# Extra filler matmuls on the tensor engine at the end of the product loop

A Trainium2 kernel in raw Bass, reviewed for correctness before it was run.

## The reference

~~~python
import numpy as np
import jax
import jax.numpy as jnp
def _softmax(x, axis=-1):
    return jax.nn.softmax(x, axis=axis)
def _gelu(x):
    return jax.nn.gelu(x, approximate=True)
def _silu(x):
    return jax.nn.silu(x)
def _sigmoid(x):
    return jax.nn.sigmoid(x)
def _layernorm(x, axis=-1, eps=1e-05):
    m = jnp.mean(x, axis=axis, keepdims=True)
    v = jnp.var(x, axis=axis, keepdims=True)
    return (x - m) / jnp.sqrt(v + eps)
def _scatter_add(tgt, idx, src, axis=0):
    return tgt.at[idx].add(src)
def _segment_sum(src, seg, n):
    return jax.ops.segment_sum(src, seg, n)
kernel_name = 'mk_adaln_ffn_d1_seqx_r4_611d1b'
def setup_inputs(seed: int=0):
    np.random.seed(seed)
    _w = jnp.asarray
    def _rec_inputs():
        import jax
        import jax.numpy as jnp
        _rk = jax.random.key(seed)
        x = -7.109e-05 + 0.9999 * jax.random.normal(jax.random.fold_in(_rk, 1), (64, 64, 1024), jnp.float32)
        _lenS = 64 - jax.random.randint(jax.random.fold_in(_rk, 7), (64,), 0, max(1, 64 // 4) + 1, jnp.int32)
        _lenS2 = 64 - jax.random.randint(jax.random.fold_in(_rk, 8), (64,), 0, max(1, 64 // 4) + 1, jnp.int32)
        itok_B_0_15 = jax.random.randint(jax.random.fold_in(_rk, 11), (64,), 0, 16, jnp.int32)
        return (x, itok_B_0_15)
    x, itok_B_0_15 = _rec_inputs()
    def _L0_cond_setup():
        import jax, jax.numpy as jnp
        import numpy as np
        NUM_CONDITIONS = 16
        IN_CH = 64
        OUT_CH = 64
        B = 64
        T = 1024
        key = jax.random.key(seed)
        k_x, k_w, k_c = jax.random.split(key, 3)
        x = jax.random.normal(k_x, (B, IN_CH, T), dtype=jnp.float32)
        bound = float(np.sqrt(6.0 / IN_CH))
        weights = jax.random.uniform(k_w, (NUM_CONDITIONS, IN_CH, OUT_CH), dtype=jnp.float32, minval=-bound, maxval=bound)
        condition = jax.random.randint(k_c, (B,), 0, NUM_CONDITIONS, dtype=jnp.int64)
        return {'x': x, 'weights': weights, 'condition': condition}
    _L0_cond_all = _L0_cond_setup()
    _L0_cond_in = {k: v for k, v in _L0_cond_all.items() if k in ('weights',)}
    del _L0_cond_all
    def _L0_ffn_setup():
        import jax, jax.numpy as jnp
        import numpy as np
        TOP_K = 2
        key = jax.random.key(seed)
        k0, k1, k2 = jax.random.split(key, 3)
        B, S, D, H, E = (4, 512, 1024, 1024, 8)
        sc = 1.0 / np.sqrt(D).astype(np.float32)
        x = jax.random.normal(k0, (B, S, D), dtype=jnp.float32)
        W_gate = jax.random.normal(k1, (D, E), dtype=jnp.float32) * sc
        b_gate = jnp.zeros((E,), dtype=jnp.float32)
        W_e = jax.random.normal(k2, (E, D, H), dtype=jnp.float32) * sc
        b_e = jnp.zeros((E, H), dtype=jnp.float32)
        return {'x': x, 'W_gate': W_gate, 'b_gate': b_gate, 'W_e': W_e, 'b_e': b_e}
    _L0_ffn_all = _L0_ffn_setup()
    _L0_ffn_in = {k: v for k, v in _L0_ffn_all.items() if k in ('W_gate', 'b_gate', 'W_e', 'b_e')}
    del _L0_ffn_all
    return {'x': x, 'itok_B_0_15': itok_B_0_15, 'L0_cond_weights': _L0_cond_in['weights'], 'L0_ffn_W_gate': _L0_ffn_in['W_gate'], 'L0_ffn_b_gate': _L0_ffn_in['b_gate'], 'L0_ffn_W_e': _L0_ffn_in['W_e'], 'L0_ffn_b_e': _L0_ffn_in['b_e']}
def reference(x, itok_B_0_15, L0_cond_weights, L0_ffn_W_gate, L0_ffn_b_gate, L0_ffn_W_e, L0_ffn_b_e):
    import jax
    import jax.numpy as jnp
    def _L0_cond_ref(x, weights, condition):
        import jax, jax.numpy as jnp
        import numpy as np
        NUM_CONDITIONS = 16
        IN_CH = 64
        OUT_CH = 64
        B = 64
        T = 1024
        W = weights[condition]
        return jnp.einsum('bct,bcd->bdt', x, W)
    def _L0_ffn_ref(x, W_gate, b_gate, W_e, b_e):
        import jax, jax.numpy as jnp
        import numpy as np
        TOP_K = 2
        logits = x @ W_gate + b_gate
        _, top_idx = jax.lax.top_k(logits, TOP_K)
        y_all = jax.nn.relu(jnp.einsum('bsd,edh->bseh', x, W_e) + b_e)
        y = jnp.take_along_axis(y_all, top_idx[..., None], axis=2)
        return y.mean(axis=2)
    x = x + _L0_ffn_ref(_L0_cond_ref(x, L0_cond_weights, itok_B_0_15), L0_ffn_W_gate, L0_ffn_b_gate, L0_ffn_W_e, L0_ffn_b_e)
    return x
_drawn_inputs = setup_inputs
def setup_inputs(seed=0):
    import zlib
    import numpy as np
    out = dict(_drawn_inputs(seed))
    spreads = {'L0_ffn_b_gate': (0.0, 0.1), 'L0_ffn_b_e': (0.0, 0.1)}
    factors = {}
    for name, (base, spread) in spreads.items():
        noise = np.random.default_rng([zlib.crc32(name.encode()), seed]).standard_normal(out[name].shape)
        drawn = base * np.exp(spread * noise) if base else spread * noise
        out[name] = jnp.asarray(drawn.astype(out[name].dtype))
    for name, factor in factors.items():
        out[name] = (out[name] * factor).astype(out[name].dtype)
    return out
~~~

## The kernel before

This version passed the check below.

Parts that the change does not touch are left out, as marked.

~~~python
from contextlib import ExitStack
import numpy as np
import concourse.bass as bass
from concourse import mybir
from concourse.alu_op_type import AluOpType as ALU
P = 128
F32, F32R, BF16 = mybir.dt.float32, mybir.dt.float32r, mybir.dt.bfloat16
I32, U32, F16 = mybir.dt.int32, mybir.dt.uint32, mybir.dt.float16
ACTF = mybir.ActivationFunctionType
AX = mybir.AxisListType
BANK = 512
class Chain:
    def __init__(self, eng, sem):
        self.eng, self.sem, self.n = eng, sem, 0
    def __call__(self, ins):
        self.n += 1
        ins.then_inc(self.sem, 1)
        self.eng.wait_ge(self.sem, self.n)
def build(nc, x, itok, cond_w, gate_w, gate_b, exp_w, exp_b, out, y_dram, table):
    B, C, D = x.shape
    NCOND = cond_w.shape[0]
    E, _, H = exp_w.shape
    TOK = B * C
    PAIR = P // C
    KD = D // P
    NH = H // BANK
    NTILE = TOK // P
    G = 4
    NG = NTILE // G
    EARLY = 7
    FIRST = 3
    TPE = TOK // P
    NT = 2 * TOK // P + E - 1 + EARLY
    NL = NT + 7
    COLS = E * TPE
    Q = 4
    R = P // Q
    DQ = D // Q
    NB = D // R
    WARM = 40
    LAND = 16 * E
    RUN = G * P
    W = P // 2
    KR = RUN // W
    RAW = 4
    HALF = RAW * H
    SURE = 2 * TOK // P
    OS = 4
    x_rows = x.rearrange("b c t -> (b c) t")
    y_parts = y_dram.rearrange("n (q c) -> (n q) c", q=Q)
    slots_by = table.rearrange("(c i a) o -> i c (a o)", a=Q, i=R)
    slots_all = table.rearrange("(i b w) o -> i b (w o)", i=R, w=P)
    zeros_at = table.rearrange("(p c) o -> p (c o)", p=P)
    w_rows = exp_w.rearrange("e (k p) h -> (e k p) h", p=P)
    with ExitStack() as ctx:
        def sb(name, shape, dt=F32):
            return ctx.enter_context(nc.sbuf_tensor(name, shape, dt))
        def pb(name, shape, dt=F32):
            return ctx.enter_context(nc.psum_tensor(name, shape, dt))
        def sem(name):
            return ctx.enter_context(nc.semaphore(name))
        with ExitStack() as lent:
            def lend(name, shape, dt=F32):
                return lent.enter_context(nc.sbuf_tensor(name, shape, dt))
            lend("w_hi_0", [P, 2 * HALF])
            turned = lend("turned", [P, 2, NB, P])
        w_hi = sb("w_hi", [P, 4 * HALF], F32R)
        with ExitStack() as lent:
            lend("w_lo_0", [P, 2 * HALF])
            wgb = lend("wgb", [P, NB, R])
            wgc = lend("wgc", [R, NB, E])
            LT = lend("LT", [P, P])
            ident = lend("ident", [P, P])
            more_x = lend("more_x", [P, G, D])
            from_q = lend("from_q", [P, EARLY, Q], U32)
            spread = lend("spread", [P, P])
            counts = lend("counts", [P, P])
            counts_h = lend("counts_h", [P, P], F16)
            place_hot = lend("place_hot", [P, 2 * Q, W], F16)
            run_hot = lend("run_hot", [P, 2 * Q, E, KR], F16)
            lists = lend("lists", [E * KR, 2, W], U32)
            list_high = lend("list_high", [E * KR, W])
            reach = lend("reach", [P, 2 * Q, KR + 1])
            reach_at = lend("reach_at", [P, KR + 1])
            o_first = more_x[:, 1:1 + FIRST, :]
        w_lo = sb("w_lo", [P, 4 * HALF], F32R)
        ys = sb("ys", [P, G, D])
        raw = sb("raw", [P, RAW, H])
        rows = sb("rows", [P, G, D])
        a_hi = sb("a_hi", [P, 2, D], F32R)
        a_lo = sb("a_lo", [P, 2, D], F32R)
        bias = sb("bias", [P, 2 * H])
        idx_all = sb("idx_all", [P, Q, COLS], U32)
        idx_row = sb("idx_row", [P, COLS], U32)
        idx_g = sb("idx_g", [P, 2, Q], U32)
        idx_s = sb("idx_s", [P, OS], U32)
        first = sb("first", [P, EARLY, Q], U32)
        first_f = sb("first_f", [P, EARLY])
        parted = sb("parted", [P, Q, Q])
        quarter = sb("quarter", [P, Q])
        first_to = sb("first_to", [P, EARLY], U32)
        behind = sb("behind", [P, EARLY])
        part_q = sb("part_q", [P, 1])
        empty_to = sb("empty_to", [P, 1])
        tile_e = sb("tile_e", [1, NL], I32)
        tile_s = sb("tile_s", [1, NL], I32)
        tile_c = sb("tile_c", [1, NL], I32)
        tiles_n = sb("tiles_n", [1, 1], I32)
        stack = sb("stack", [P, Q * E])
        toks_i = sb("toks_i", [P, Q * G], I32)
        toks = sb("toks", [P, Q * G])
        starts = sb("starts", [1, NG, E], I32)
        mask = sb("mask", [P, Q, E], BF16)
        short_i = sb("short_i", [P, 1], I32)
        skip = sb("skip", [P, 1])
        warm = sb("warm", [1, 2])
        o_sb = [rows[:, 2, :], rows[:, 3, :], ys[:, 2, :], ys[:, 3, :]]
        cw = raw[:, 3, :].rearrange("p (n c) -> p n c", n=NCOND)
        bd = raw[:, 2, 0:G * P].rearrange("p (g c) -> p g c", g=G)
        ones_f = raw[:, 2, G * P:G * P + P]
        before = raw[:, 2, G * P + P:G * P + P + P // 2].bitcast(BF16)
        ones = raw[:, 2, G * P + P + P // 2:G * P + 2 * P].bitcast(BF16)
        spare = bias[:, 0:COLS]
        count_i = bias[:, COLS:COLS + P].bitcast(I32)
        zero = bias[0:1, H:2 * H]
        chunk = [raw[:, 0, :], raw[:, 1, :], bias[:, 0:H], bias[:, H:2 * H]]
        fetched = [raw[:, 0, :], raw[:, 1, :]]
        early_t = bias[:, H:2 * H]
        taken = [G * P + 2 * P]
        def small(n):
            at = taken[0]
            taken[0] += n
            assert taken[0] <= H
            return raw[:, 2, at:at + n]
        rev = small(E)
        rev_i = small(E).bitcast(I32)
        top = small(Q)
        w12 = small(2 * Q).rearrange("p (r s) -> p r s", r=2)
        place = small(2 * Q).rearrange("p (r s) -> p r s", r=2)
        low = small(Q).bitcast(F16)
        high = small(2 * Q)
        high_hot = small(2 * Q * KR).rearrange("p (c k) -> p c k", k=KR)
        so_far = small(E)[0:1]
        cnt_f = small(E)[0:1]
        cnt_i = small(E)[0:1].bitcast(I32)
        ntile_i = small(E)[0:1].bitcast(I32)
        ntile = small(E)[0:1]
        prefix = small(4 * E)[0:1].rearrange("p (r e) -> p r e", r=2)
        jump = small(E)[0:1]
        less = small(Q * E)[0:1].rearrange("p (a e) -> p a e", e=E)
        gb = small(Q * E)[0:1]
        words = idx_all[:, :, :].rearrange("p a c -> p (a c)").bitcast(F32)
        used = [0]
        def word(n, parts=P):
            at = used[0]
            used[0] += n
            return words[0:parts, at:at + n]
        sorted8 = word(Q * E).rearrange("p (g e) -> p g e", g=Q)
        each_e = word(E)
        found8 = word(Q * E).bitcast(U32).rearrange("p (g e) -> p g e", g=Q)
        oh = word(2 * Q * E).rearrange("p (r g e) -> p r g e", r=2, g=Q)
        picked = word(2 * Q * E).rearrange("p (r g e) -> p r g e", r=2, g=Q)
        ge_at = words[0:1, used[0]:used[0] + NL * (E - 1)]
        cond = word(B, parts=1).bitcast(I32)
        ge = ge_at.rearrange("p (t e) -> p t e", t=NL)
        assert used[0] - B + NL * (E - 1) <= COLS * Q
        lines = idx_row[:, :].bitcast(F32)
        sums = lines[0:1, 0:2 * NL].rearrange("p (r t) -> p r t", r=2)
        it_f = lines[0:1, 2 * NL:3 * NL]
        it_i = lines[0:1, 0:NL].bitcast(I32)
        halves = ge_at[:, 0:NL]
        assert 3 * NL <= COLS
        psO = [pb(f"psO{i}", [P, D]) for i in range(2)]
        psG = pb("psG", [P, BANK])
        psR = pb("psR", [P, BANK])
        ranks_at, sums_at = slice(0, Q * E), slice(2 * Q * E, 3 * Q * E)
        psX = pb("psX", [P, BANK])
        psL = pb("psL", [P, BANK])
        total_at, from_at = slice(Q * E, Q * E + E), slice(0, Q)
        s_xin = [sem(f"s_xin{i}") for i in range(2 * G)]
        s_xout = [sem(f"s_xout{i}") for i in range(G)]
        s_yout = [sem(f"s_yout{i}") for i in range(G)]
        s_raw0 = [sem(f"s_raw0{i}") for i in range(RAW)]
        s_raw = [sem(f"s_raw{i}") for i in range(RAW)]
        s_copy = [sem(f"s_copy{i}") for i in range(2)]
        s_sc = [sem(f"s_sc{i}") for i in range(NG)]
        s_first = [sem(f"s_first{i}") for i in range(EARLY)]
        s_yx = [sem(f"s_yx{i}") for i in range(2)]
        s_from = sem("s_from")
        s_run, s_fill2, s_list = sem("s_run"), sem("s_fill2"), sem("s_list")
        s_yg = [sem(f"s_yg{i}") for i in range(2)]
        s_cond, s_cw, s_cw2, s_gw, s_gr, s_gb = sem("s_cond"), sem("s_cw"), sem("s_cw2"), sem("s_gw"), sem("s_gr"), sem("s_gb")
        s_fill, s_spare, s_const, s_clr, s_dve = sem("s_fill"), sem("s_spare"), sem("s_const"), sem("s_clr"), sem("s_dve")
        s_bd0, s_bd, s_y, s_yc, s_turn = sem("s_bd0"), sem("s_bd"), sem("s_y"), sem("s_yc"), sem("s_turn")
        s_wg, s_g, s_LT, s_u = sem("s_wg"), sem("s_g"), sem("s_LT"), sem("s_u")
        s_mask, s_rank, s_rr, s_sched = sem("s_mask"), sem("s_rank"), sem("s_rr"), sem("s_sched")
        s_hi, s_split, s_bias = sem("s_hi"), sem("s_split"), sem("s_bias")
        s_to, s_pad, s_same = sem("s_to"), sem("s_pad"), sem("s_same")
        s_zt, s_ahi, s_alo, s_mm = sem("s_zt"), sem("s_ahi"), sem("s_alo"), sem("s_mm")
        s_bo, s_out, s_add = sem("s_bo"), sem("s_out"), sem("s_add")
        s_tab, s_idx, s_ixg, s_ixs, s_sp, s_step = (
            sem("s_tab"), sem("s_idx"), sem("s_ixg"), sem("s_ixs"), sem("s_sp"), sem("s_step"))
        CHUNK_AT = [1, 3, 6, 9, 12, 15, 18, 21]
        STORES = range(NTILE - G, NTILE)
        left = range(0, NTILE - G, 2)
        SPLITS = {5: 0, 7: 1, 10: 2, 13: 3, 16: 4, 19: 5, 23: 6, 26: 7}
        GATE = {G * g + 5: g for g in range(NG - 1)}
        GATE2 = {G * g + 6: g for g in range(NG - 1)}
        UNSTACK = {G * g + 7: g for g in range(NG - 1)}
        RANKS = {G * g + 9: g for g in range(NG - 2)}
        FILL = {G * g + 11: g for g in range(NG - 2)}
        LIST = {G * g + 12: g for g in range(NG - 3)}
        READS = {G * t + 15: t for t in range(G)}
        FROM = {G * t + 19: t for t in range(G)}
        HIGH = G * G * P
        X = 2 * G
        def x_at(s):
            return rows[:, s, :] if s < G else more_x[:, s - G, :]
        def tile(i, c):
            return i * 4 + c, i * 2 + c // 2, c % 4
        def turns(t):
            n, half, m = t
            return half - (2 if m % 2 else 3)
        def out_of(t):
            n, half, m = t
            return o_first[:, n, :] if isinstance(n, int) and n < FIRST else o_sb[m]
        def guard(eng):
            n = eng.value_load(tiles_n[0:1, 0:1], min_val=SURE, max_val=NT)
            def there(t, do):
                with eng.If(n > t):
                    do()
            return there
        def always(t, do):
            do()
        with nc.Block() as block:
            @block.sync
            def _(sp):
                def load(n):
                    sp.dma_start(x_at(n % X), x_rows[n * P:(n + 1) * P, :]).then_inc(s_xin[n % X], 16)
                def store(n):
                    sp.wait_ge(s_xin[n % X], n // X * 16 + 16)
                    sp.dma_start(out[n * P:(n + 1) * P, :], x_at(n % X)).then_inc(s_xout[n % G], 16)
                def read_first(t):
                    sp.wait_ge(s_sc[t], LAND)
                    for q in range(Q):
                        sp.dma_start(first[q * R:(q + 1) * R, t, :], slots_by[:, t, :]).then_inc(s_first[t], 16)
                at = [sp.alloc_register(f"start{e}") for e in range(E)]
                def table_out(g):
                    sp.wait_ge(s_list, g + 1)
                    if g:
                        sp.wait_ge(s_sc[g - 1], LAND)
                    else:
                        sp.wait_ge(s_fill, 16)
                    sp.load(at, starts[0:1, g, :])
                    for e in range(E):
                        to = sp.snap(at[e], min_val=0, max_val=E * TOK - RUN)
                        sp.dma_start(table[bass.ds(to, RUN), :].rearrange("(k w) o -> k (w o)", k=KR),
                                     lists[e * KR:(e + 1) * KR, g % 2, :]).then_inc(s_sc[g], 16)
                def load_bias(e):
                    sp.dma_start(bias[:, bass.ds((e % 2) * H, H)],
                                 exp_b[bass.ds(e, 1), :].rearrange("o h -> (o h)").partition_broadcast(P)
                                 ).then_inc(s_bias, 16)
                def load_chunk(e, k):
                    sp.dma_start(raw[:, k % RAW, :], w_rows[bass.ds(e * D + k * P, P), :]).then_inc(s_raw[k % RAW], 16)
                def copy(c):
                    if c >= 2:
                        sp.wait_ge(s_copy[c % 2], c // 2 * 16)
                    at = slice(left[c] * P, (left[c] + 2) * P)
                    sp.dma_start(out[at, :].rearrange("(o r) d -> r o d", o=2),
# ... lines 270 to 273 left out
                for a in range(Q):
                    sp.dma_start(gb[:, a * E:(a + 1) * E], gate_b.rearrange("(o e) -> o e", o=1)).then_inc(s_gb, 16)
                for n in range(NTILE):
                    if n in STORES:
                        store(n)
                    elif n + X < NTILE:
                        sp.wait_ge(s_y, n + 1)
                        load(n + X)
                    if n in LIST:
                        table_out(LIST[n])
                    if n in READS:
                        read_first(READS[n])
                sp.wait_ge(s_y, NTILE - 2)
                copy(0)
                copy(1)
# ... lines 289 to 307 left out
                sp.wait_ge(s_sched, 1)
                sp.wait_ge(s_bd, NTILE * PAIR)
                for k in range(KD):
                    if k >= RAW:
# ... lines 312 to 325 left out
            def _(pool):
                own = Chain(pool, s_clr)
                own(nc.gpsimd.memset(ident[:, :], 0.0))
                nc.gpsimd.memset(ones, 1.0)
                own(nc.gpsimd.memset(ones_f, 1.0))
                nc.gpsimd.affine_select(out=ident[:, :], in_=ident[:, :], compare_op=ALU.not_equal, fill=1.0,
# ... lines 332 to 411 left out
                load_first(5)
                load_first(6)
                early(0)
                load_first(7)
                early(1)
                early(2)
                early(3)
                early(4)
                pool.wait_ge(s_pad, 16)
                scatter_early(0)
                early(5)
                scatter_early(1)
                early(6)
                scatter_early(2)
                pool.wait_ge(s_y, NTILE - G)
                pool.wait_ge(s_idx, 1)
                gather(tile(0, EARLY))
                gather(tile(0, EARLY + 1))
                scatter_early(3)
                regather(tile(0, 9))
                scatter_early(4)
                regather(tile(0, 10))
                scatter_early(5)
                regather(tile(0, 11))
                scatter_early(6)
                pool.wait_ge(s_idx, 2)
                scatter(tile(0, 7))
                with pool.Fori(2, (SURE - 4) // 4, 1) as i:
                    for c in range(4):
                        regather(tile(i, c + 4))
                        scatter(tile(i, c))
                there = guard(pool)
                with pool.Fori((SURE - 4) // 4, (NT + 3) // 4, 1) as i:
                    for c in range(4):
                        there(i * 4 + c, lambda: (there(i * 4 + c + 4, lambda: regather(tile(i, c + 4))),
                                                  scatter(tile(i, c))))
            @block.tensor
            def _(pe):
                def product(n, j):
                    pe.wait_ge(s_xin[j], (n - j) * (16 // X) + 16)
                    pe.wait_ge(s_bd, n * PAIR + PAIR)
                    if not (isinstance(n, int) and n < 2):
                        pe.wait_ge(s_yc, n - 1)
                    for h in range(D // BANK):
                        last = nc.tensor.matmul(psO[j % 2][:, h * BANK:(h + 1) * BANK], bd[:, j % G, :],
                                                x_at(j)[:, h * BANK:(h + 1) * BANK], start=True, stop=True)
                    last.then_inc(s_y, 1)
                def gate(g, odd, half):
                    if half == 0:
                        if not (isinstance(g, int) and g == 0):
                            pe.wait_ge(s_LT, g)
                        pe.wait_ge(s_turn, g * G + G)
                    for b in range(half * (NB // 2), (half + 1) * (NB // 2)):
                        j = b % Q
                        last = nc.tensor.matmul(psG[j * R:(j + 1) * R, 0:P], wgb[:, b, :], turned[:, odd, b, :],
                                                start=(b < Q), stop=(b >= NB - Q), skip_group_check=True,
                                                tile_position=(0, j * R))
                    if half:
                        last.then_inc(s_g, 1)
                def fill(g):
                    pe.wait_ge(s_run, g + 1)
                    if g:
                        pe.wait_ge(s_list, g)
                    for c in range(2 * Q):
                        last = nc.tensor.matmul(psL[0:E * KR, 0:W], run_hot[:, c, :, :].rearrange("p e k -> p (e k)"),
                                                place_hot[:, c, :], start=(c == 0), stop=(c == 2 * Q - 1))
                    last.then_inc(s_fill2, 1)
                def unstack(g):
                    pe.wait_ge(s_LT, g + 1)
                    if not (isinstance(g, int) and g == 0):
                        pe.wait_ge(s_rr, g)
                    nc.tensor.matmul(psR[:, sums_at], LT[:, :], stack[:, :], start=True, stop=False)
                    nc.tensor.matmul(psR[:, sums_at], ones_f[0:1, :], gb, start=False, stop=True).then_inc(s_u, 1)
                def ranks(g):
                    pe.wait_ge(s_mask, g + 1)
                    for a in range(Q - 1):
                        nc.tensor.matmul(psR[:, (a + 1) * E:Q * E].rearrange("p (a e) -> p a e", e=E), ones,
                                         mask[:, a:a + 1, :].to_broadcast([P, Q - 1 - a, E]), start=(a == 0),
                                         stop=False, skip_group_check=True)
                    nc.tensor.matmul(psR[:, ranks_at], before, mask[:, :, :].rearrange("p a e -> p (a e)"),
                                     start=False, stop=True, skip_group_check=True)
                    for a in range(Q):
                        last = nc.tensor.matmul(psR[:, total_at], ones, mask[:, a, :], start=(a == 0), stop=(a == Q - 1))
                    last.then_inc(s_rank, 1)
                def products(t, ps, e, slot, ks=range(KD), hooks={}):
                    n, half, m = t
                    p = m % 2
                    for k in ks:
                        if k in hooks:
                            hooks[k]()
                        if k == RAW:
                            pe.wait_ge(s_split, (e + 1) * KD)
                        for a, ws in ((a_hi, (w_hi, w_lo)), (a_lo, (w_hi,))):
                            for w in ws:
                                for h in range(NH):
                                    last = nc.tensor.matmul(
                                        ps[:, h * BANK:(h + 1) * BANK], a[:, p, k * P:(k + 1) * P],
                                        w[:, bass.ds(slot + (k * H + h * BANK), BANK)],
                                        start=(k == 0 and a is a_hi and w is w_hi),
                                        stop=(k == KD - 1 and a is a_lo))
                    if ks[-1] == KD - 1:
                        last.then_inc(s_mm, 1)
                def early_products(t, ks=range(KD), hooks={}):
                    if ks[0] == 0:
                        pe.wait_ge(s_alo, t + 1)
                        pe.wait_ge(s_split, RAW)
                        if t >= 2:
                            pe.wait_ge(s_bo, t - 1)
                        else:
                            pe.wait_ge(s_yc, NTILE - 1 + t)
                    products(tile(0, t), psO[t % 2], 0, 0, ks, hooks)
                def all_products(t):
                    n, half, m = t
                    e = pe.value_load(tile_e[0:1, bass.ds(n, 1)], min_val=0, max_val=E - 1)
                    slot = pe.snap((e % 2) * (2 * HALF))
                    pe.wait_ge(s_alo, n + 1)
                    pe.wait_ge(s_split, e * KD + RAW)
                    pe.wait_ge(s_bo, n - 1)
                    products(t, psO[m % 2], e, slot)
                pe.wait_ge(s_const, 1)
                for _ in range(WARM):
                    nc.tensor.matmul(psO[0][:, 0:P], ones, before, start=True, stop=True)
                for n in range(NTILE):
                    product(n, n % X)
                    if n == G - 1:
                        pe.wait_ge(s_gw, 16 * Q)
                        pe.wait_ge(s_same, 1)
                        nc.tensor.matmul(psX[:, 0:NB * E], spread[0:R, :], wgc[:, :, :].rearrange("p b e -> p (b e)"),
                                         start=True, stop=True).then_inc(s_gr, 1)
                    if n == G + 1:
                        pe.wait_ge(s_wg, 1)
                        pe.wait_ge(s_gb, 16 * Q)
                    if n in GATE2:
                        gate(GATE2[n], GATE2[n] % 2, 1)
                    if n in UNSTACK:
                        unstack(UNSTACK[n])
                    if n in RANKS:
                        ranks(RANKS[n])
                    if n in GATE:
                        gate(GATE[n], GATE[n] % 2, 0)
                    if n in FILL:
                        fill(FILL[n])
                early_products(0, hooks={3: lambda: ranks(NG - 2), 4: lambda: gate(NG - 1, 1, 0),
                                         5: lambda: gate(NG - 1, 1, 1), 7: lambda: unstack(NG - 1)})
                early_products(1, hooks={0: lambda: fill(NG - 2), 2: lambda: ranks(NG - 1), 7: lambda: fill(NG - 1)})
                early_products(2)
                early_products(3)
                early_products(4)
                early_products(5)
                early_products(6)
                pe.wait_ge(s_sched, 1)
                all_products(tile(0, EARLY))
                with pe.Fori(2, SURE // 4, 1) as i:
                    for c in range(4):
                        all_products(tile(i, c))
                there = guard(pe)
                with pe.Fori(SURE // 4, (NT + 3) // 4, 1) as i:
                    for c in range(4):
                        there(i * 4 + c, lambda: all_products(tile(i, c)))
            @block.scalar
            def _(act):
                act.dma_start(cw[0:C, :, :], cond_w.rearrange("n c d -> c n d")).then_inc(s_cw, 16)
                act.wait_ge(s_bd0, 1)
                nc.scalar.activation(warm[:, :], warm[:, :], ACTF.Relu)
                act.wait_ge(s_cond, 16)
                regs = [act.alloc_register(f"cond{i}") for i in range(G * PAIR)]
                def conditions(g):
                    act.load(regs, cond[0:1, g * (G * PAIR):(g + 1) * (G * PAIR)])
                def diagonal(s):
                    for i in range(PAIR):
                        c = act.snap(regs[s * PAIR + i], min_val=0, max_val=NCOND - 1)
                        at = slice(C * i, C * (i + 1))
                        nc.scalar.copy(bd[at, s, C * i:C * (i + 1)],
                                       cw[at, bass.ds(c, 1), :].rearrange("p o c -> p (o c)")).then_inc(s_bd, 1)
                def y_out(n):
                    s = n % G
                    act.wait_ge(s_y, n + 1)
                    if n >= G:
                        act.wait_ge(s_yout[s], n // G * 16)
                        act.wait_ge(s_turn, n - G + 1)
                    nc.scalar.copy(ys[:, s, :].rearrange("p (q k j) -> p q k j", q=Q, k=KD),
                                   psO[n % 2][:, :].rearrange("p (k q j) -> p q k j", q=Q, k=KD)).then_inc(s_yc, 1)
                    act.wait_ge(s_yc, n + 1)
                    act.dma_start(y_dram[1 + n * P:1 + (n + 1) * P, :], ys[:, s, :]).then_inc(s_yout[s], 16)
                def logits_out(g):
                    act.wait_ge(s_g, g + 1)
                    if g:
                        act.wait_ge(s_u, g)
                    nc.scalar.copy(LT[:, :], psG[:, 0:P]).then_inc(s_LT, 1)
                def split_first(k):
                    act.wait_ge(s_raw0[k % RAW], (k // RAW + 1) * 16)
                    nc.scalar.copy(w_hi[:, k * H:(k + 1) * H], chunk[k % RAW]).then_inc(s_hi, 1)
                def split_hi(h):
                    for k in range(RAW):
                        at = ((h + 2) % 4) * HALF + k * H
                        act.wait_ge(s_raw[k], h * 16 + 16)
                        nc.scalar.copy(w_hi[:, bass.ds(at, H)], raw[:, k, :]).then_inc(s_hi, 1)
                def relu(t):
                    n, half, m = t
                    act.wait_ge(s_bo, n + 1)
                    nc.scalar.activation(out_of(t), out_of(t), ACTF.Relu, scale=0.5).then_inc(s_out, 1)
                def early_hi(t):
                    act.wait_ge(s_zt, t + 1)
                    if t >= 2:
                        act.wait_ge(s_mm, t - 1)
                    nc.scalar.copy(a_hi[:, t % 2, :], early_t).then_inc(s_ahi, 1)
                def parts(t):
                    n, half, m = t
                    act.wait_ge(s_zt, n + 1)
                    act.wait_ge(s_mm, n - 1)
                    nc.scalar.copy(a_hi[:, m % 2, :], ys[:, m % 2, :]).then_inc(s_ahi, 1)
                conditions(0)
                act.wait_ge(s_cw, 16)
                nc.scalar.copy(cw[C:P, :, :], cw[0:C, :, :]).then_inc(s_cw2, 1)
                act.wait_ge(s_cw2, 1)
                act.wait_ge(s_bd0, 2)
                for s in range(G):
                    diagonal(s)
                for n in range(NTILE):
                    if n % G == 0 and n < NTILE - G:
                        conditions(n // G + 1)
                    y_out(n)
                    if n < NTILE - G:
                        diagonal(n % G)
                    if n in SPLITS:
                        split_first(SPLITS[n])
                    if n in GATE2:
                        logits_out(GATE2[n])
                    if n == NTILE - 4:
                        early_hi(0)
                early_hi(1)
                logits_out(NG - 1)
                relu(tile(0, 0))
                early_hi(2)
                relu(tile(0, 1))
                early_hi(3)
                early_hi(4)
                relu(tile(0, 2))
                for g in range(NG):
                    act.wait_ge(s_sc[g], LAND)
                act.wait_ge(s_yout[0], 16 * NG)
                act.wait_ge(s_turn, NTILE)
                for q in range(Q):
                    act.dma_start(ys[q * R:(q + 1) * R, 0, :].rearrange("p (b w) -> p b w", w=P).bitcast(U32),
                                  slots_all).then_inc(s_tab, 16)
                relu(tile(0, 3))
                early_hi(5)
                relu(tile(0, 4))
                early_hi(6)
                relu(tile(0, 5))
                reg = act.alloc_register("split_a")
                act.reg_mov(reg, 0)
                def split_to(target):
                    with act.While(lambda: act.snap(reg) < target):
                        split_hi(act.snap(reg))
                        act.reg_add(reg, reg, 1)
                def needed(n):
                    e = act.value_load(tile_e[0:1, bass.ds(n, 1)], min_val=0, max_val=E - 1)
                    split_to(act.snap(e * 2))
                def ahead(n):
                    to = act.value_load(tile_s[0:1, bass.ds(n, 1)], min_val=0, max_val=2 * E)
                    with act.If(act.snap(reg) < to):
                        split_hi(act.snap(reg))
                        act.reg_add(reg, reg, 1)
                def step(i, c, run):
                    v = i * 4 + c
                    run(v - 1, lambda: (run(v, lambda: parts(tile(i, c))),
                                        needed(v - 1), relu(tile(i, c - 1)),
                                        run(v, lambda: ahead(v))))
                act.wait_ge(s_sched, 1)
                parts(tile(0, EARLY))
                ahead(EARLY)
                relu(tile(0, EARLY - 1))
                step(2, 0, always)
                with act.Fori(2, SURE // 4 - 1, 1) as i:
                    for c in range(4):
                        step(i, c + 1, always)
                there = guard(act)
                with act.Fori(SURE // 4 - 1, (NT + 4) // 4, 1) as i:
                    for c in range(4):
                        step(i, c + 1, there)
                split_to(2 * (E - 1))
            @block.vector
            def _(dve):
                own = Chain(dve, s_dve)
                V = nc.vector
# ... lines 698 to 732 left out
                def gate_blocks():
                    dve.wait_ge(s_gr, 1)
                    for a in range(Q):
                        at = slice(a * R, (a + 1) * R)
                        own(V.tensor_copy(wgb[at, :, a * E:(a + 1) * E],
                                          psX[at, 0:NB * E].rearrange("p (b e) -> p b e", e=E)))
                    dve.sem_inc(s_wg, 1)
                def split_first(k):
# ... lines 741 to 763 left out
                def slots(g):
# ... lines 765 to 778 left out
                    shape = [P, 2 * Q, W]
                    own(V.tensor_tensor(place_hot[:, :, :], counts_h[:, 0:W].unsqueeze(1).to_broadcast(shape),
                                        low.unsqueeze(2).to_broadcast(shape), ALU.is_equal))
                    own(V.tensor_tensor(high_hot, reach[:, :, 0:KR], reach[:, :, 1:KR + 1], ALU.subtract))
# ... lines 783 to 806 left out
                def schedule():
# ... lines 808 to 822 left out
                    SH = [1, NL, E - 1]
# ... lines 824 to 878 left out
                def parts(t):
# ... lines 880 to 882 left out
                    V.tensor_tensor(a_lo[:, p, :], ys[:, p, :], a_hi[:, p, :], ALU.subtract).then_inc(s_alo, 1)
                for n in range(NTILE):
                    if n == G:
                        gate_blocks()
                    if n == NTILE - 3:
                        early_lo(0)
                    if n in UNSTACK:
# ... lines 890 to 897 left out
                    if n in SPLITS:
                        split_first(SPLITS[n])
                    if n == NTILE - 4:
                        turn_early(0)
                list_out(NG - 3)
# ... lines 903 to 992 left out
_INS = ["x", "itok_B_0_15", "L0_cond_weights", "L0_ffn_W_gate", "L0_ffn_b_gate", "L0_ffn_W_e", "L0_ffn_b_e"]
def kernel(**inputs):
# ... lines 995 to 1000 left out
    for name in _INS:
# ... lines 1002 to 1005 left out
        aps.append(nc.dram_tensor(f"in_{name}", a.shape, _mybir.dt.from_np(a.dtype), kind="ExternalInput").ap())
# ... lines 1007 to 1009 left out
    out = nc.dram_tensor("out", (tokens + P, features), F32, kind="ExternalOutput").ap()
    y_dram = nc.dram_tensor("y_rows", (tokens + P, features), F32).ap()
    table = nc.dram_tensor("slot_table", (experts * tokens, 1), U32).ap()
# ... lines 1013 to 1016 left out
~~~

## The change

The tensor engine has little to do between the last conditional product and the first expert products, and its clock gate can fall back to half rate there. The change issues `KEEP = 9` full-width 16-bit matmuls in the last trip of the product loop so that the array stays busy. They use operands already on chip: `ones` as weights and a flat 512-column view of `place_hot` as the moving side. Their results go to `psX`, a bank whose contents are no longer needed, so nothing downstream changes.

~~~diff
--- before.py
+++ after.py
@@ -37,8 +37,9 @@
     R = P // Q
     DQ = D // Q
     NB = D // R
     WARM = 40
+    KEEP = 9
     LAND = 16 * E
     RUN = G * P
     W = P // 2
     KR = RUN // W
@@ -125,8 +126,9 @@
         zero = bias[0:1, H:2 * H]
         chunk = [raw[:, 0, :], raw[:, 1, :], bias[:, 0:H], bias[:, H:2 * H]]
         fetched = [raw[:, 0, :], raw[:, 1, :]]
         early_t = bias[:, H:2 * H]
+        wide = place_hot[:, :, :].rearrange("p c w -> p (c w)")
         taken = [G * P + 2 * P]
         def small(n):
             at = taken[0]
             taken[0] += n
@@ -548,8 +550,11 @@
                     if n in RANKS:
                         ranks(RANKS[n])
                     if n in GATE:
                         gate(GATE[n], GATE[n] % 2, 0)
+                    if n == NTILE - 1:
+                        for _ in range(KEEP):
+                            nc.tensor.matmul(psX[:, :], ones, wide, start=True, stop=True)
                     if n in FILL:
                         fill(FILL[n])
                 early_products(0, hooks={3: lambda: ranks(NG - 2), 4: lambda: gate(NG - 1, 1, 0),
                                          5: lambda: gate(NG - 1, 1, 1), 7: lambda: unstack(NG - 1)})
~~~

## The check

The check is the build for the chip, then a run in the instruction-level simulator with its race detector on. The run must end, and the outputs must be finite and agree with the reference within bounds. The ways it can end:

A. it passes
B. a data race: two accesses to the same memory (SBUF, PSUM or DRAM) that nothing orders, a PSUM bank conflict among them
C. a semaphore race: a wait that different increments can meet, or an increment or clear that is not ordered with a wait and can change what the wait sees
D. deadlock or hang: instructions wait on each other for ever, whether the build finds the cycle, the simulator stops, or the run times out
E. NaN or inf turns up in an output or on the way
F. wrong values: finite, but they differ from the reference by more than the check allows
G. a read of memory that was never written or still holds another tile's data, or an access out of bounds
H. the build refuses the kernel: no space, an operand or instruction that the hardware rules do not allow, or a check of the builder such as low-precision accumulation
I. the chip stops the program with an error

## The review, before the run

The added work is nine matmuls in trip `n == NTILE - 1`, with `NTILE = 32`. They write all of `psX`, read `ones` and `wide`, and carry no wait and no increment.

**Destination bank.** The only other tensor write to `psX` is the gate broadcast at `n == G - 1`. Its visible reader is `gate_blocks`, which ends with `dve.sem_inc(s_wg, 1)`. The tensor engine waits `s_wg >= 1` at n = 5, long before n = 31. The PSUM tensors take 4 + 4 banks, so `psX` has a bank to itself. The nine writes are on one engine, each with `start=True`, and no visible code reads the result. This is safe.

**Weights.** `ones` is set before `s_const`, and `ranks(NG - 1)` still uses it later in `early_products(1)`. It is live and constant here.

**Shapes and dtypes.** `wide` is 8 x 64 = 512 columns, which is one bank of fp32 output. `ones` is bf16 and `place_hot` is fp16. The other visible matmuls pair equal 16-bit types, so the mix is new, but neither side is fp32. A refusal is possible and not likely.

**Initialised data.** `fill(4)` at n = 27 waited `s_run >= 5`, so `place_hot` has been written in full. No NaN is expected, and the result is unused.

**Semaphore counts.** No increment was added. `fill(5)` still raises `s_fill2` to 6 after the filler, in tensor-engine order. If the vector engine guards its rewrite with `s_fill2`, the `slots(6)` rewrite is ordered behind the filler reads.

**The moving operand against the vector engine.** This place deserves the least trust. `place_hot` has one buffer, rewritten for every group by `own(V.tensor_tensor(place_hot[:, :, :], ...))` in `slots(g)`. Its safe reading window for group g runs from `s_run >= g + 1` to the `s_fill2` increment in `fill(g)`.

`FILL = {G * g + 11: g ...}` gives fills at n = 11, 15, 19, 23, 27, 31, so trip 31 holds `fill(5)`. The filler stands before that call, so it also stands before `pe.wait_ge(s_run, g + 1)` with g = 5. `fill(4)` at n = 27 has already released the buffer. `ranks(5)` at n = 29 has released the ranks that `slots(5)` needs. The vector engine may therefore be rewriting `place_hot` for group 5 during trips 29 to 31.

Other edges that could order that write before the filler:
- `product(31)` waits `s_yc >= 30`. Through the Scalar engine's `early_hi(0)`, this reaches the vector engine's `turn_early(0)` at its trip 28. `slots(5)` needs `ranks(5)` from tensor trip 29, so it most naturally comes later.
- `gate(6)` at n = 29 waits `s_turn >= 28`, which is also too early.
- `unstack(6)` at n = 31 waits `s_LT >= 7` and `s_rr >= 6`. `s_LT` comes from Scalar and leads back to logits. `s_rr` protects `psR` and means that the vector engine has read group 5's ranks and totals.

The question comes down to where `slots` increments `s_rr`, in lines not shown. The `psR` reads feed `place`, then `low` and `high`, then `place_hot`. The natural point is right after those reads, since the tensor engine stalls on it in `unstack`. A separate `s_run` for the one-hot operands also suggests that `s_rr` does not cover them. In that case nothing orders the `place_hot` write of `slots(5)` against nine reads of the same bytes. The discarded result does not matter to a race detector. If `s_rr` is raised only after `place_hot` is complete, the filler is ordered and the version passes.

**Deadlock and numerics.** The filler waits on nothing, and no output depends on `psX`. Neither is a concern.

Chances: A 0.29, B 0.61, C 0.01, D 0.01, E 0.01, F 0.01, G 0.02, H 0.03, I 0.01.

Forecast: B

## The result

The version failed with a data race.

~~~text
RaceCondition: Single-core race (core 0)
WRITE(place_hot) without proper synchronization with prior op READ(place_hot) which is PE instruction #440, but this WRITE is only synchronized with PE instructions through #393.
Prior Instruction I-2261 :  PE Matmult out=[dt.float32@psX_set:[[512, 128], [1, 512]]] in=[dt.float16@place_hot_set:[[512, 128], [1, 512]], dt.bfloat16@raw_set+5504:[[8192, 128], [1, 128]]] start_tensor_calc=True stop_tensor_calc=True tile_size=(128, 128) tile_position=(0, 0) 
Current Instruction I-7429 : DVE TensorTensor wait:S[s_dve]>=122 out=[dt.float16@place_hot_set:[[512, 128], [1, 512]]] in=[dt.float16@counts_h_set:[[128, 128], [0, 8], [1, 64]], dt.float16@raw_set+5704:[[8192, 128], [1, 8], [0, 64]]] op=AluOpType.is_equal  update:S[s_dve]++1
~~~

## The repair

A later version passed the same check. Against the failing version:

~~~diff
--- before.py
+++ after.py
@@ -32,19 +32,19 @@
     TPE = TOK // P
     NT = 2 * TOK // P + E - 1 + EARLY
     NL = NT + 7
     COLS = E * TPE
     Q = 4
     R = P // Q
     DQ = D // Q
     NB = D // R
     WARM = 40
-    KEEP = 9
+    KEEP = 16
     LAND = 16 * E
     RUN = G * P
     W = P // 2
     KR = RUN // W
     RAW = 4
     HALF = RAW * H
     SURE = 2 * TOK // P
     OS = 4
     x_rows = x.rearrange("b c t -> (b c) t")
@@ -121,19 +121,19 @@
         ones_f = raw[:, 2, G * P:G * P + P]
         before = raw[:, 2, G * P + P:G * P + P + P // 2].bitcast(BF16)
         ones = raw[:, 2, G * P + P + P // 2:G * P + 2 * P].bitcast(BF16)
         spare = bias[:, 0:COLS]
         count_i = bias[:, COLS:COLS + P].bitcast(I32)
         zero = bias[0:1, H:2 * H]
         chunk = [raw[:, 0, :], raw[:, 1, :], bias[:, 0:H], bias[:, H:2 * H]]
         fetched = [raw[:, 0, :], raw[:, 1, :]]
         early_t = bias[:, H:2 * H]
-        wide = place_hot[:, :, :].rearrange("p c w -> p (c w)")
+        wide = raw[:, 2, G * P + P:G * P + 2 * P].bitcast(BF16)
         taken = [G * P + 2 * P]
         def small(n):
             at = taken[0]
             taken[0] += n
             assert taken[0] <= H
             return raw[:, 2, at:at + n]
         rev = small(E)
         rev_i = small(E).bitcast(I32)
         top = small(Q)
@@ -547,19 +547,19 @@
                         gate(GATE2[n], GATE2[n] % 2, 1)
                     if n in UNSTACK:
                         unstack(UNSTACK[n])
                     if n in RANKS:
                         ranks(RANKS[n])
                     if n in GATE:
                         gate(GATE[n], GATE[n] % 2, 0)
                     if n == NTILE - 1:
                         for _ in range(KEEP):
-                            nc.tensor.matmul(psX[:, :], ones, wide, start=True, stop=True)
+                            nc.tensor.matmul(psX[:, 0:2 * P], ones, wide, start=True, stop=True)
                     if n in FILL:
                         fill(FILL[n])
                 early_products(0, hooks={3: lambda: ranks(NG - 2), 4: lambda: gate(NG - 1, 1, 0),
                                          5: lambda: gate(NG - 1, 1, 1), 7: lambda: unstack(NG - 1)})
                 early_products(1, hooks={0: lambda: fill(NG - 2), 2: lambda: ranks(NG - 1), 7: lambda: fill(NG - 1)})
                 early_products(2)
                 early_products(3)
                 early_products(4)
                 early_products(5)
~~~

## Which parts matter

Each of these was run through the same check:

- only the part of the repair at lines 41 to 41 (from `KEEP = 9`) of the failing version: failed with a data race, as before
- only the part of the repair at lines 130 to 130 (from `wide = place_hot[:, :, :].rearrange("p c w -> p (c w)")`) of the failing version: was refused by the build ("AssertionError: matmul output free dimension mismatch: expected 256 (rhs free dimension), but got 512 /   line 1018, in kernel: build(nc, *aps, out, y_dram, table) /   line 450, in build: @block.tensor")
- only the part of the repair at lines 556 to 556 (from `nc.tensor.matmul(psX[:, :], ones, wide, start=True, stop=True)`) of the failing version: was refused by the build ("AssertionError: matmul output free dimension mismatch: expected 512 (rhs free dimension), but got 256 /   line 1018, in kernel: build(nc, *aps, out, y_dram, table) /   line 450, in build: @block.tensor")
- the repair without its part at lines 41 to 41 (from `KEEP = 9`) of the failing version: passed the check
- the repair without its part at lines 130 to 130 (from `wide = place_hot[:, :, :].rearrange("p c w -> p (c w)")`) of the failing version: was refused by the build ("AssertionError: matmul output free dimension mismatch: expected 512 (rhs free dimension), but got 256 /   line 1018, in kernel: build(nc, *aps, out, y_dram, table) /   line 450, in build: @block.tensor")
- the repair without its part at lines 556 to 556 (from `nc.tensor.matmul(psX[:, :], ones, wide, start=True, stop=True)`) of the failing version: was refused by the build ("AssertionError: matmul output free dimension mismatch: expected 256 (rhs free dimension), but got 512 /   line 1018, in kernel: build(nc, *aps, out, y_dram, table) /   line 450, in build: @block.tensor")

## Why

**The fault.** The filler reads a buffer outside the only window in which the tensor engine may read it. `wide = place_hot[:, :, :].rearrange("p c w -> p (c w)")` makes `place_hot` the moving operand. There is one `place_hot`, which `slots(g)` on the vector engine rewrites for every group. For group g the tensor engine's window opens at `pe.wait_ge(s_run, g + 1)` in `fill(g)` and closes when `fill(g)` increments `s_fill2`.

In trip 31 the filler stands before `if n in FILL:`. That trip holds `fill(5)`, so the filler runs before `pe.wait_ge(s_run, 6)`. `fill(4)`, in trip 27, had already given the buffer back.

**The numbers in the message.** Count one instruction per matmul call, from 1:

- Through trip 28 there are 40 warm-up, 58 product, 1 spread, 96 + 96 gate, 12 unstack, 40 ranks and 40 fill matmuls. That makes 383.
- In trip 29 the product takes 384 and 385. `ranks(5)` takes 386 to 393, and the last of these raises `s_rank`.
- Then come half 0 of `gate(6)` (394 to 409), product 30 (410, 411), half 1 of `gate(6)` (412 to 427), product 31 (428, 429) and `unstack(6)` (430, 431).
- The nine filler matmuls are 432 to 440, and `fill(5)` begins at 441.

So #393 is the end of `ranks(5)` and #440 is the last filler. The write is therefore the `place_hot` write of `slots(5)`, ordered after `ranks(5)` and after nothing later on the tensor engine. The message shows the read coming first in this run. The wait on `s_rr` in `unstack(6)`, which precedes the filler, had thus passed before the write. It is not a fence for `place_hot`.

**The repair.** The new `wide` is `raw[:, 2, G * P + P:G * P + 2 * P].bitcast(BF16)`. That is `before` and `ones` side by side: 128 words, or 256 bf16 columns. `ranks` reads both up to `ranks(NG - 1)`, which is later in tensor-engine order, so they are still live constants at the filler. The contended read is gone, so this is a cure.

`psX[:, 0:2 * P]` only fits the output to 256 columns. The build refuses either of these two lines without the other. Together, with `KEEP` left at 9, they pass. `KEEP = 16` has no part in it: alone it still races, and the repair passes without it.

**Not settled.** The waits inside `slots` and the place where `s_rr` is raised are in lines left out. That #393 reaches the vector engine through `s_rank` is inferred from the count. Placing the filler inside `fill(5)`, between its wait and its last increment, might also be ordered; not run.

## On a chip

Probably no wrong output: the racing accesses are a read by the filler and a write by the vector engine, the write is not changed by the read, and the torn values go only to `psX`, which no code shown reads afterwards. This rests on the code and was not run on a chip. The Trainium skill, "Trainium Architecture — The Big Picture", does call unsynchronised concurrent access to the same memory a real hazard, and the same misplaced read could do harm if its result were used.

## The review in hindsight

The forecast was right, and so was the place. The deciding step was to fix the reading window of `place_hot` and see that the filler "also stands before `pe.wait_ge(s_run, g + 1)` with g = 5", while "`fill(4)` at n = 27 has already released the buffer". It then went through other waits ahead of the filler and reduced the question to `s_rr`, whose increment is in lines left out.

Its argument there held: a separate `s_run` for the one-hot operands suggests that `s_rr` does not cover them. The message bears this out, since the filler's read, which follows the wait on `s_rr` in `unstack(6)`, came before the write. Its #393 counts out to the end of `ranks(5)`, the release that the review named. The mixed fp16 and bf16 operands, rated a small risk, got through the build. One slip is the remark that the other visible matmuls pair equal 16-bit types, since the conditional products, `gate` and `unstack` use fp32 operands and the expert products float32r; nothing turned on it.

## What to carry to other kernels

When an added instruction borrows an existing buffer as a dummy operand, find that buffer's next writer and the wait and increment that bound its reading window, and check that the new read lies between them in program order. A discarded result does not excuse the read: the race detector judges the access and not the use of the value. Constants that stay live past the new instruction are the safer operand, as the passing repair shows. A wait that protects another buffer, such as `s_rr` for `psR` here, should not be counted as a fence without checking.
